# A change to a kernel

A Trainium2 kernel in raw Bass. Each change is traced through the code before it is run; then its result is given, and at the end why.

## The inputs

The reference program's inputs, by name, type and shape:

~~~text
L0_attn_x: float32 [8, 256, 128]
L0_attn_Wq: float32 [128, 128]
L0_attn_Wk: float32 [128, 128]
L0_attn_Wv: float32 [128, 128]
L0_attn_Wo: float32 [128, 128]
L0_attn_lq1: float32 [8]
L0_attn_lk1: float32 [8]
L0_attn_lq2: float32 [8]
L0_attn_lk2: float32 [8]
L0_ffn_Wr: float32 [128, 8]
L0_ffn_br: float32 [8]
L0_ffn_W1: float32 [8, 128, 512]
L0_ffn_b1: float32 [8, 512]
L0_ffn_g1: float32 [8, 512]
L0_ffn_be1: float32 [8, 512]
L0_ffn_W2: float32 [8, 512, 128]
L0_ffn_b2: float32 [8, 128]
L0_ffn_g2: float32 [8, 128]
L0_ffn_be2: float32 [8, 128]
~~~

## The kernel

This version passes the check below. Parts that the changes do not touch are left out, as marked.

~~~python
from contextlib import ExitStack
import math
import concourse.bass as bass
from concourse import mybir
F32 = mybir.dt.float32
BF16 = mybir.dt.bfloat16
I32 = mybir.dt.int32
U32 = mybir.dt.uint32
ALU = mybir.AluOpType
ACT = mybir.ActivationFunctionType
X = mybir.AxisListType.X
P = 128
BATCH, SEQ, DIM = 8, 256, 128
TOK = BATCH * SEQ
TT = TOK // P
# ... lines 16 to 21 stand in the diff
VD = DIM // HEADS
SLOTS, MAXSLOT = 8, 6
LAMBDA_INIT = 0.8 - 0.6 * math.exp(-0.3 * 6)
GUARD = 2.0 ** 60
A_STEPS, B_STEPS, D_STEPS = 10, 5, 5
PACK = 8
def experts(eng, eid, n, count):
    v = eng.value_load(eid[0:1, bass.ds(n, 1)], min_val=0, max_val=NE ** PACK - 1)
    return [(v >> (3 * k)) & (NE - 1) for k in range(count)]
class Steps:
    def __init__(self, eng, sem):
        self.eng, self.sem, self.n = eng, sem, 0
    def __call__(self, ins):
        ins.then_inc(self.sem, 1)
        self.n += 1
        self.eng.wait_ge(self.sem, self.n)
class LoopSteps:
    def __init__(self, eng, sem):
        self.eng, self.sem, self.base, self.n = eng, sem, 0, 0
    def start(self, base):
        self.base, self.n = base, 0
    def __call__(self, ins):
        ins.then_inc(self.sem, 1)
        self.n += 1
        self.eng.wait_ge(self.sem, self.base + self.n)
def build(nc, x, Wq, Wk, Wv, Wo, lq1, lk1, lq2, lk2, Wr, br, W1, b1, g1, be1, W2, b2, g2, be2, out, stages=("f1", "at", "f2")):
    with ExitStack() as ctx:
        def sb(name, shape, dt=F32):
# ... lines 50 to 59 stand in the diff
        xn = sb("xn", [P, TT, DIM])
        w1s = sb("w1s", [P, NE * FF])
        w2s = sb("w2s", [P, NE, FC, DIM])
        w2c = sb("w2c", [P, NE * FC * DIM])
        wrs = sb("wrs", [P, NE])
        rows = sb("rows", [96, P])
        cols = sb("cols", [P, 96])
# ... lines 67 to 73 stand in the diff
        b1p = sb("b1p", [3, NE * FF], BF16)
        ident = sb("ident", [P, P])
        ones = sb("ones", [P, P])
        mean_w = sb("mean_w", [P, P])
        ones16 = sb("ones16", [P, P], BF16)
        before = sb("before", [P, P], BF16)
        eps_c = sb("eps_c", [P, 1])
# ... lines 81 to 88 left out
        mv = sb("mv", [P, TT, 2])
# ... lines 90 to 94 left out
        oh = sb("oh", [P, TOPK, TT, NE])
        m12 = sb("m12", [P, TOPK, TT])
        mw = sb("mw", [P, TT])
        picked = sb("picked", [P, TT, NE], BF16)
        gate = sb("gate", [P, TOPK, TT])
        gden = sb("gden", [P, TT])
# ... lines 101 to 104 left out
        tri = sb("tri", [P, NE, NE])
        rank = sb("rank", [P, TT, NE])
        posf = sb("posf", [P, TOPK * TT])
        posi = sb("posi", [P, TOPK * TT], I32)
# ... lines 109 to 115 stand in the diff
        slot_f = sb("slot_f", [P, 40])
        slot_i = sb("slot_i", [P, 40], U32)
        slot_u = sb("slot_u", [P, 40], U32)
        dest_f = sb("dest_f", [P, 40])
        dest_u = sb("dest_u", [P, 40], U32)
        ecmp = sb("ecmp", [1, 48, NE])
        eidf = sb("eidf", [1, 48])
# ... lines 123 to 142 stand in the diff
        s_ld_w = sem("s_ld_w")
        s_ld_w2 = sem("s_ld_w2")
        s_ld_w1 = sem("s_ld_w1")
        s_bc = sem("s_bc")
        s_ld_a = sem("s_ld_a")
        s_lam = sem("s_lam")
        s_const = sem("s_const")
        s_pool = sem("s_pool")
        s_dve = sem("s_dve")
        s_cols = sem("s_cols")
        s_colc = sem("s_colc")
        s_b1 = sem("s_b1")
        s_b1d = sem("s_b1d")
        s_w2g = sem("s_w2g")
        s_mean = sem("s_mean")
# ... lines 158 to 163 stand in the diff
        mask_k = sb("mask_k", [P, P], BF16)
        neg_half = sb("neg_half", [P, 32])
        wrow = sb("wrow", [P, 4, DIM])
        wqkvo = sb("wqkvo", [P, 4, DIM])
# ... lines 168 to 171 left out
        neg_lam = sb("neg_lam", [P, 1])
        ast = sb("ast", [P, 2, 6])
        amv = sb("amv", [P, 2, 2])
        ave = sb("ave", [P, 2])
# ... lines 176 to 189 stand in the diff
        mx = sb("mx", [P, 2 * SUB])
        mpart = sb("mpart", [P, 2, P], BF16)
        prob = sb("prob", [P, 2, 2, 3 * P])
        rsum = sb("rsum", [P, 2, SUB])
        ow = sb("ow", [P, 2, SUB, VD])
        od = sb("od", [P, 2, HEADS, VD])
        osq = sb("osq", [P, 2, HEADS, VD])
        oms = sb("oms", [P, 2 * HEADS])
        orr = sb("orr", [P, 2 * HEADS])
        vnew = sb("vnew", [P, 2, DIM])
        oT = sb("oT", [P, 2 * P])
# ... lines 201 to 217 stand in the diff
                    sp.wait_ge(S[f"yld{b % 2}"], b // 2 * 32)
                for k in range(TOPK):
                    sp.dma_start(yk[:, k, 2 * b:2 * b + 2, :], rows_k[:, k, 2 * b:2 * b + 2, :]).then_inc(S[f"yld{b % 2}"], 16)
            if last:
                for b in range(BATCH):
                    sp.wait_ge(S["comb"], 2 * b + 2)
                    sp.dma_start(out[b].rearrange("(u p) d -> p u d", p=P), xs[:, 2 * b:2 * b + 2, :]).then_inc(s_out, 16)
        def moe_gpsimd(pool, S):
            pool.wait_ge(S["xnst"], 16)
            pool.wait_ge(S["slot"], 1)
            def gather(n, u):
# ... lines 229 to 250 stand in the diff
                act.wait_ge(S["xnTp"], g + 1)
                if g:
                    act.wait_ge(S["lgp"], g)
# ... lines 254 to 299 stand in the diff
                pe.wait_ge(S["xn"], 4 * g + 4)
                if g >= 2:
                    pe.wait_ge(S["xnTc"], g - 1)
                for j in range(4):
                    last = pe.transpose(bank[g % 2][:, j * P:(j + 1) * P], xn[:, 4 * g + j, :], ident[:])
                last.then_inc(S["xnTp"], 1)
                pe.wait_ge(S["xnTc"], g + 1)
# ... lines 307 to 309 left out
                last.then_inc(S["lgp"], 1)
            pe.wait_ge(S["picked"], 1)
# ... lines 312 to 318 left out
            for t in range(TT):
                last = pe.matmul(bank[4][:, 0:NE], ones16[:], picked[:, t, :], start=(t == 0), stop=(t == TT - 1))
            last.then_inc(S["rankp"], 1)
            for c in range(TOPK * TT):
                if c % 8 == 0:
                    pe.wait_ge(S["oh"], c // 8 + 1)
                last = pe.matmul(bank[5][:, 0:80], oh_lo[:, c, :], oh_hi[:, c, :, :], start=(c == 0), stop=(c == TOPK * TT - 1))
            last.then_inc(S["slotp"], 1)
            pe.wait_ge(S["eid"], 1)
# ... lines 328 to 382 stand in the diff
            for t in range(TT):
                dve.bn_stats(stats[:, t, :], xs[:, t, :]).then_inc(S["lstep"], 1)
            for t in range(TT):
                dve.wait_ge(S["lstep"], t + 1)
                dve.bn_aggr(mv[:, t, :], stats[:, t, :]).then_inc(S["mv"], 1)
            dve.wait_ge(S["sd"], 1)
            step(dve.reciprocal(rstd[:], sdev[:]))
            for t in range(TT):
                dve.tensor_scalar(xn[:, t, :], xs[:, t, :], mv[:, t, 0:1], rstd[:, t:t + 1],
                                  ALU.subtract, ALU.mult).then_inc(S["xn"], 1)
            dve.wait_ge(S["lgp"], 4)
# ... lines 394 to 405 left out
            dve.tensor_tensor(picked[:], oh[:, 0], oh[:, 1], ALU.add).then_inc(S["picked"], 1)
            dve.tensor_tensor(mw[:], m12[:, 1, :], m12[:, 0, :], ALU.subtract).then_inc(S["top"], 1)
            dve.wait_ge(S["rankp"], 1)
# ... lines 409 to 423 left out
            for q in range(4):
# ... lines 425 to 431 left out
                dve.tensor_scalar(oh_hi[:, c, 1, :], oh_hi[:, c, 1, :], row_id[:], None, ALU.mult).then_inc(S["oh"], 1)
# ... lines 433 to 443 left out
            ins.then_inc(S["eid"], 1)
            dve.wait_ge(S["slotp"], 1)
            step(dve.tensor_copy(slot_t[:], bank[5][:, 40:80]))
            step(dve.scalar_tensor_tensor(slot_f[:], bank[5][:, 0:40], float(P), slot_t[:], ALU.mult, ALU.add))
            step(dve.tensor_scalar(slot_i[:], slot_f[:], float(TOK - 1), None, ALU.add))
            dve.tensor_scalar(slot_u[:], slot_i[:], TOK - 1, None, ALU.bitwise_and).then_inc(S["slot"], 1)
            step(dve.scalar_tensor_tensor(dest_f[:], slot_f[:], 0.0, spare[:], ALU.is_equal, ALU.mult))
            dve.tensor_tensor(dest_u[:], dest_f[:], slot_f[:], ALU.add).then_inc(S["dest"], 1)
# ... lines 452 to 515 stand in the diff
                for t in (2 * b, 2 * b + 1):
                    if k:
                        dve.wait_ge(S["pcomb"], t + 1)
                    dve.scalar_tensor_tensor(xs[:, t, :], yk[:, k, t, :], gate[:, k, t:t + 1], xs[:, t, :], ALU.mult, ALU.add
                                             ).then_inc(S["comb" if k else "pcomb"], 1)
        def turns(eng, turn):
            for t in range(3):
                turn(t, t % 2)
            with eng.Fori(0, (BATCH - 3) // 2) as i:
                for u in range(2):
                    turn(i * 2 + (3 + u), (3 + u) % 2)
            for t in range(BATCH - 1, BATCH + 3):
                turn(t, t % 2)
        def stages_of(t):
# ... lines 530 to 535 stand in the diff
                hold_pool(S["pcomb"], b * 2 + 1)
                pool.tensor_tensor(ysum[:], y[:, 0], y[:, 1], ALU.add).then_inc(S["pcomb"], 1)
                hold_pool(S["pcomb"], b * 2 + 2)
                x2 = xs[:, bass.ds(b * 2, 2), :]
                pool.tensor_tensor(x2, x2, ysum[:], ALU.add).then_inc(S["comb"], 1)
            def hold_pool(semaphore, n):
                pool.wait_ge(semaphore, n)
                pool.tensor_tensor(gpad[:, 1:2], eps_c[0:1, :], eps_c[0:1, :], ALU.add)
            def turn(t, par):
# ... lines 545 to 548 left out
                if D_:
                    pool.wait_ge(A["msq"], t - 2)
                    pool.tensor_tensor(orr[:], oms[:], neg_half[:, 0:2 * HEADS], ALU.pow).then_inc(A["rms"], 1)
# ... lines 552 to 555 left out
        def att_scalar(act):
# ... lines 557 to 559 left out
            act.copy(wqkvo[:, 1:3], bank[7][:, P:3 * P].rearrange("p (a b) -> p a b", a=2)).then_inc(A["wTc"], 1)
            act.wait_ge(A["lam"], 1)
            act.activation(lam_e[:], lam_s[:], ACT.Exp).then_inc(A["lame"], 1)
            def turn(t, par):
# ... lines 564 to 569 left out
                def expo(g):
                    act.wait_ge(A["st"], c * 8 + g + 1)
# ... lines 572 to 581 left out
                if C_:
                    act.wait_ge(A["mTp"], c + 1)
                    act.copy(mxT[:], bank[1][:, 0:3 * P // 2].bitcast(BF16)).then_inc(A["mTc"], 1)
# ... lines 585 to 591 left out
                if A_:
                    act.wait_ge(A["xTp"], t + 1)
                    act.copy(axT[:], bank[1][:, 0:2 * P]).then_inc(A["xTc"], 1)
# ... lines 595 to 597 left out
                if A_:
                    for u in range(2):
# ... lines 600 to 603 left out
                        act.copy(qk[:, :, u, :], o[:, 0:2 * DIM].rearrange("p (a b) -> p a b", a=2)).then_inc(A["qkv"], 1)
                        act.copy(vnew[:, u, :], o[:, 2 * DIM:3 * DIM]).then_inc(A["vc"], 1)
# ... lines 606 to 609 left out
                if D_:
                    act.wait_ge(A["oTp"], d + 1)
                    act.copy(oT[:], bank[1][:, 0:2 * P]).then_inc(A["oTc"], 1)
                if C_:
                    expo(6)
                    expo(7)
                if A_:
                    turned(kT, bank[2][:], "k", 0, t, par)
# ... lines 618 to 623 stand in the diff
            pe.wait_ge(A["wTc"], 1)
            def turn8(src, u, dst):
                for hp in range(HEADS):
# ... lines 627 to 629 left out
            def turn(t, par):
# ... lines 631 to 664 left out
                def values(g):
# ... lines 666 to 669 left out
                    at = dict(tile_position=(0, 32 * (g % 4)))
# ... lines 671 to 738 left out
        def att_vector(dve, step):
            dve.wait_ge(s_ld_a, 80)
            step(dve.tensor_tensor(lam_p[:], lam_in[:, 0:4:2, :], lam_in[:, 1:4:2, :], ALU.mult))
            dve.tensor_reduce(lam_s[:], lam_p[:], X, ALU.add).then_inc(A["lam"], 1)
# ... lines 743 to 747 left out
            def statistics(a):
                for u in range(2):
                    dve.bn_stats(ast[:, u, :], xs[:, bass.ds(a * 2 + u, 1), :]).then_inc(A["astep"], 1)
                    a_step.n += 1
                dve.wait_ge(A["astep"], a_step.base + a_step.n)
                dve.memset(hold[:, 0:1], 0.0)
                for u in range(2):
                    dve.bn_aggr(amv[:, u, :], ast[:, u, :]).then_inc(A["astep"], 1)
                    a_step.n += 1
                dve.wait_ge(A["astep"], a_step.base + a_step.n)
                dve.tensor_scalar(ave[:], amv[:, :, 1], EPS, None, ALU.add).then_inc(A["var"], 1)
            def norm(a):
                dve.wait_ge(A["rs"], a + 1)
                for u in range(2):
# ... lines 762 to 768 stand in the diff
                    a_step(dve.tensor_scalar(qk2, qk2, GUARD, -GUARD, ALU.min, ALU.max))
                a_step(dve.tensor_copy(part[:, j], qk2))
                if j < 2:
                    a_step(dve.tensor_tensor(qk2, qk2, part[:, j], ALU.subtract))
            def pieces(a):
                if not (isinstance(a, int) and a == 0):
# ... lines 775 to 802 left out
            def weigh(d):
# ... lines 804 to 808 left out
                second = rsum[:].rearrange("p u (j s g) -> p (u j) s g", s=2, g=4)[:, :, 1, :]
# ... lines 810 to 836 left out
                    dve.wait_ge(sems["f1"]["comb"], t + 1)
# ... lines 838 to 874 left out
                    assert b_step.n == B_STEPS, b_step.n
                if D_:
                    assert d_step.n == D_STEPS, d_step.n
# ... lines 878 to 884 stand in the diff
            step(dve.tensor_tensor(b1lo[:], b1lo[:], b1hi[:, 1, :], ALU.subtract))
            dve.tensor_copy(b1hi[:, 2, :], b1lo[:]).then_inc(s_b1, 1)
            w2cv = w2c[:].rearrange("p (a c d) -> p a c d", a=NE, c=FC)
            dve.wait_ge(s_b2m, 1)
            for h in range(2):
                step(dve.tensor_copy(b2p[:, 512 * h:512 * h + 512], bank[6 + h][:]))
            dve.sem_inc(s_b2c, 1)
# ... lines 892 to 901 left out
        def weights_tensor(pe):
            pe.wait_ge(s_colc, 1)
            pe.wait_ge(s_ld_w2, 16)
            for h in range(2):
                for a in range(4):
                    e = 4 * h + a
                    o = bank[6 + h][:, a * DIM:(a + 1) * DIM]
                    for c in range(FC):
                        j = 32 + e * FC + c
# ... lines 911 to 916 stand in the diff
                for c in range(FC):
                    last = pe.matmul(bank[1 + h][:].rearrange("p (a d) -> p a d", d=DIM), mean_w[:],
                                     w2cv[:, 4 * h:4 * h + 4, c, :], start=(c == 0), stop=(c == FC - 1))
# ... lines 920 to 924 left out
        def _(sp):
            sp.dma_start(xs[:], x.rearrange("b (u p) d -> p (b u) d", p=P)).then_inc(s_ld_x, 16)
            sp.dma_start(wrs[:], Wr).then_inc(s_ld_w, 16)
            sp.dma_start(rows[0:32, :], g1.rearrange("a (c p) -> (a c) p", p=P)).then_inc(s_ld_w, 16)
            sp.dma_start(rows[32:64, :], be1.rearrange("a (c p) -> (a c) p", p=P)).then_inc(s_ld_w, 16)
# ... lines 930 to 935 stand in the diff
                sp.dma_start(wrow[:, j, :], w).then_inc(s_ld_a, 16)
            sp.wait_ge(s_b1, 1)
            for j in range(3):
                sp.dma_start(b1p[j:j + 1, :], b1hi[:, j, :]).then_inc(s_b1d, 16)
            for k in sems:
                moe_sync(sp, sems[k], k == list(sems)[-1])
            sp.wait_ge(s_out, 16 * BATCH)
        @block.gpsimd
        def _(pool):
            st = Steps(pool, s_pool)
            st(pool.memset(ones[:], 1.0))
            pool.affine_select(out=ident[:], in_=ones[:], compare_op=ALU.is_equal, fill=0.0, base=0,
                               pattern=[[-1, P]], channel_multiplier=1).then_inc(s_const, 1)
            pool.memset(mean_w[:], 1.0 / FF).then_inc(s_const, 1)
            pool.memset(eps_c[:], EPS).then_inc(s_const, 1)
            st(pool.memset(ones16[:], 1.0))
            pool.affine_select(out=before[:], in_=ones16[:], compare_op=ALU.is_gt, fill=0.0, base=0,
                               pattern=[[1, P]], channel_multiplier=-1).then_inc(s_const, 1)
            st(pool.memset(e_lt[:], 1.0))
            pool.affine_select(out=e_lt[:], in_=e_lt[:], compare_op=ALU.is_gt, fill=0.0, base=0,
                               pattern=[[1, NE], [-1, NE]], channel_multiplier=0).then_inc(s_const, 1)
            io = dict(channel_multiplier=0, allow_small_or_imprecise_dtypes=True)
            pool.iota(first_w[:], pattern=[[-1, NE]], base=NE, **io).then_inc(s_const, 1)
            pool.iota(lo_iota[:], pattern=[[1, P]], base=0, **io).then_inc(s_const, 1)
            pool.iota(tile_iota[:], pattern=[[1, 48]], base=0, **io).then_inc(s_const, 1)
            pool.iota(tcol[:], pattern=[[TT, TOPK], [1, TT]], base=0, **io).then_inc(s_const, 1)
            pool.iota(spare[:], pattern=[[P, 40]], base=1 + TOPK * TOK, channel_multiplier=1, allow_small_or_imprecise_dtypes=True).then_inc(s_const, 1)
            pool.iota(row_id[:], pattern=[[0, 1]], base=1, channel_multiplier=1, allow_small_or_imprecise_dtypes=True).then_inc(s_const, 1)
# ... lines 964 to 966 left out
            pool.affine_select(out=mask_k[:], in_=mask_q[:], compare_op=ALU.is_ge, fill=-BIG, base=0,
                               pattern=[[1, P]], channel_multiplier=-1).then_inc(s_const, 1)
            pool.wait_ge(s_const, 12)
            pool.affine_select(out=mask_q[:], in_=mask_q[:], compare_op=ALU.is_ge, fill=-BIG, base=0,
                               pattern=[[-1, P]], channel_multiplier=1).then_inc(s_const, 1)
# ... lines 972 to 976 left out
            st(pool.affine_select(out=sel2[:], in_=sel2[:], compare_op=ALU.is_ge, fill=0.0, base=0,
                                  pattern=[[-64, 2], [-3, HEADS]], channel_multiplier=1))
            st(pool.affine_select(out=sel2[:], in_=sel2[:], compare_op=ALU.is_ge, fill=0.0, base=2,
                                  pattern=[[64, 2], [3, HEADS]], channel_multiplier=-1))
            pool.tensor_tensor(sel[:], sel2[:, 0, :], sel2[:, 1, :], ALU.add).then_inc(s_const, 1)
            st(pool.memset(vaug[:], 0.0))
            pool.memset(vaug[:, :, :, :, VD:VD + 1], 1.0).then_inc(s_const, 1)
# ... lines 984 to 991 stand in the diff
            for h in range(2):
                pool.tensor_tensor(w2c[:].rearrange("p (a d) -> p a d", d=DIM)[:, 16 * h:16 * h + 16, :],
                                  w2s[:, 4 * h:4 * h + 4].rearrange("p a c d -> p (a c) d"),
# ... lines 995 to 1000 stand in the diff
            att_gpsimd(pool, sems["f1"])
            moe_gpsimd(pool, sems["f2"])
        @block.scalar
# ... lines 1004 to 1013 stand in the diff
                att_tensor(pe) if k == "at" else moe_tensor(pe, sems[k], n == 0)
        @block.vector
        def _(dve):
# ... lines 1017 to 1019 left out
            moe_vector(dve, sems["f1"], step, True)
            att_vector(dve, step)
            moe_vector(dve, sems["f2"], step, False)
            for b in range(BATCH):
                combine_vector(dve, sems["f2"], b)
# ... lines 1025 to 1028 left out
def kernel(**inputs):
# ... lines 1030 to 1035 left out
    for name in _INS:
        a = _np.ascontiguousarray(inputs[name])
        arrays[f"in_{name}_dram"] = a
        args.append(nc.dram_tensor(f"in_{name}_dram", a.shape, _mybir.dt.from_np(a.dtype), kind="ExternalInput").ap())
    args.append(nc.dram_tensor("out_0_dram", (BATCH, SEQ, DIM), F32, kind="ExternalOutput").ap())
# ... lines 1041 to 1043 left out
~~~

## The check

Each version is built for the chip and then run in the instruction-level simulator with its race detector on. The run must end, and the outputs must be finite and agree with the reference within bounds. A version can fail by a data race, a semaphore race, a deadlock, NaN or inf, wrong values, a read of memory that it has not written, or a refusal by the build. The simulator fills memory that was never written with NaN and refuses most reads of bytes that still belong to an earlier tile.

## Change 1, to the kernel above

~~~diff
--- before.py
+++ after.py
@@ -16,6 +16,7 @@
 NE, TOPK, FF = 8, 2, 512
 FC = FF // P
 SLOT_TILES = TOPK * TOK // P + NE - 1
+PAIRS = (SLOT_TILES + 1) // 2
 EPS = 1e-5
 BIG = 3.0e38
 HEADS, HD, SUB = 8, 8, 16
@@ -50,10 +51,9 @@
             return ctx.enter_context(nc.sbuf_tensor(name, shape, dt))
         def sem(name):
             return ctx.enter_context(nc.semaphore(name))
-        bank = [ctx.enter_context(nc.psum_tensor(f"bank{i}", [P, 512], F32)) for i in range(3)]
-        quad = ctx.enter_context(nc.psum_tensor("quad", [P, 4, 512], F32))
-        bank += [quad[:, i, :] for i in range(4)]
-        bank.append(ctx.enter_context(nc.psum_tensor("bank7", [P, 512], F32)))
+        banks = ctx.enter_context(nc.psum_tensor("bank", [P, 8, 512], F32))
+        bank = [banks[:, i, :] for i in range(8)]
+        quad = banks[:, 3:7, :]
         xn_dram = nc.dram_tensor("xn_scratch", [TOK, DIM], F32).ap()
         y_dram = nc.dram_tensor("y_scratch", [1 + TOPK * TOK + 40 * P, DIM], F32).ap()
         xs = sb("xs", [P, TT, DIM])
@@ -67,7 +67,14 @@
         b2row = sb("b2row", [1, NE * DIM])
         b2p = sb("b2p", [P, NE * DIM])
         g2b = sb("g2b", [P, NE * DIM])
-        be2b = sb("be2b", [P, NE * DIM])
+        be2r = sb("be2r", [NE, DIM])
+        be2p = sb("be2p", [P, DIM])
+        rep8 = sb("rep8", [NE, P])
+        own_t = sb("own_t", [P, TT])
+        be2x = sb("be2x", [P, TT, DIM])
+        gmix = sb("gmix", [P, TOPK, TT, NE])
+        gsum = sb("gsum", [P, TT * NE])
+        gsT = sb("gsT", [P, P])
         brb = sb("brb", [P, NE])
         b1lo = sb("b1lo", [32, P])
         b1hi = sb("b1hi", [32, 3, P], BF16)
@@ -109,7 +116,8 @@
         hi_i = sb("hi_i", [P, TOPK * TT], I32)
         hi_f = sb("hi_f", [P, TOPK * TT])
         lo_f = sb("lo_f", [P, TOPK * TT])
-        oh_lo = sb("oh_lo", [P, TOPK * TT, P], BF16)
+        wide16 = sb("wide16", [P, 2 * HEADS * 2 * P], BF16)
+        oh_lo = wide16[:].rearrange("p (a e) -> p a e", e=P)
         oh_hi = sb("oh_hi", [P, TOPK * TT, 2, 40], BF16)
         tcol = sb("tcol", [P, TOPK * TT])
         slot_t = sb("slot_t", [P, 40])
@@ -123,20 +131,21 @@
         epk = sb("epk", [1, 2, 40])
         eid = sb("eid", [1, 40], I32)
         xg = sb("xg", [P, 4, DIM])
-        xT = sb("xT", [P, 2, P])
-        hh = sb("hh", [P, 2, FF])
-        hT = sb("hT", [P, 2, FF])
-        st1 = sb("st1", [P, 2, 6])
-        mv1 = sb("mv1", [P, 2, 2])
-        sd1 = sb("sd1", [P, 2, 1])
-        r1 = sb("r1", [P, 2, 1])
-        yy = sb("yy", [P, 2, DIM])
-        st2 = sb("st2", [P, 2, 6])
-        mv2 = sb("mv2", [P, 2, 2])
-        sd2 = sb("sd2", [P, 2, 1])
-        r2 = sb("r2", [P, 2, 1])
-        yz = sb("yz", [P, 2, DIM])
-        yo = sb("yo", [P, 2, DIM])
+        xT = sb("xT", [P, 2, 2, P])
+        wide32 = sb("wide32", [P, 2 * 2 * FF])
+        hh = wide32[:].rearrange("p (u j f) -> p u j f", u=2, j=2)
+        hT = sb("hT", [P, 2, 2, FF])
+        st1 = sb("st1", [P, 2, 2, 6])
+        mv1 = sb("mv1", [P, 2, 2, 2])
+        sd1 = sb("sd1", [P, 2, 2])
+        r1 = sb("r1", [P, 2, 2])
+        yy = sb("yy", [P, 2, 2, DIM])
+        st2 = sb("st2", [P, 2, 2, 6])
+        mv2 = sb("mv2", [P, 2, 2, 2])
+        sd2 = sb("sd2", [P, 2, 2])
+        r2 = sb("r2", [P, 2, 2])
+        yz = sb("yz", [P, 2, 2, DIM])
+        yo = sb("yo", [P, 2, 2, DIM])
         yk = sb("yk", [P, TOPK, TT, DIM])
         ysum = sb("ysum", [P, 2, DIM])
         s_ld_x = sem("s_ld_x")
@@ -158,6 +167,9 @@
         s_w2c = sem("s_w2c")
         s_b2m = sem("s_b2m")
         s_b2c = sem("s_b2c")
+        s_be2m = sem("s_be2m")
+        s_be2c = sem("s_be2c")
+        s_be2x = sem("s_be2x")
         s_out = sem("s_out")
         ident16 = sb("ident16", [P, P], BF16)
         mask_q = sb("mask_q", [P, P], BF16)
@@ -176,14 +188,14 @@
         ars = sb("ars", [P, 2])
         axn = sb("axn", [P, 2, DIM])
         axT = sb("axT", [P, 2 * P])
-        qk = sb("qk", [P, 2, 2, DIM])
-        part = sb("part", [P, 3, 2, 2 * DIM], BF16)
+        qk = hT[:, 0, 0, :].rearrange("p (a u d) -> p a u d", a=2, u=2)
+        part = hT[:, 1].bitcast(BF16).rearrange("p j f -> p (j f)")[:, 0:3 * 4 * DIM].rearrange("p (j w e) -> p j w e", j=3, w=2)
         q6 = sb("q6", [P, 2 * SUB, SLOTS, HD], BF16)
         k6 = sb("k6", [P, 2 * SUB, SLOTS, HD], BF16)
         vaug = sb("vaug", [P, 2, 2, HEADS, 32])
         oTs = sb("oTs", [P, 2, 2, 2 * P])
-        kT = sb("kT", [P, 2, HEADS, 2 * P], BF16)
-        qT = sb("qT", [P, 2, HEADS, 2 * P], BF16)
+        kT = wide16[:].rearrange("p (u g e) -> p u g e", u=2, g=HEADS)
+        qT = wide32[:].bitcast(BF16).rearrange("p (u g e) -> p u g e", u=2, g=HEADS)
         mxT = sb("mxT", [P, 3 * P], BF16)
         sel = sb("sel", [P, HEADS], BF16)
         sel2 = sb("sel2", [P, 2, HEADS])
@@ -201,17 +213,17 @@
         a_names = ("wT wTc lam lame var rs xn xTp xTc proj qkv vc kcopy kTp kTc qTp qTc s smax mparts mTp mTc "
                    "st prob o oTv ot ow msq rms onorm oTp oTc res x2 vaug astep bstep dstep").split()
         A = {n: sem(f"at_{n}") for n in a_names}
-        names = ("mv sd xn xnst xnTp xnTc lgp top gexp gate picked rankp oh slotp slot eid "
+        names = ("mv sd xn xnst xnTp xnTc lgp top gexp picked rankp oh slotp slot eid "
                  "xg0 xg1 xg2 xg3 xTp xTc h relu bn mv1 sq1 hTp hTc A ya mv2 sq2 yz yf yst0 yst1 "
-                 "dest yld0 yld1 pcomb comb lstep").split()
+                 "dest yld0 yld1 pcomb comb lstep gsum gTp gTc be2 be2a").split()
         sems = {k: {n: sem(f"{k}_{n}") for n in names} for k in stages if k != "at"}
         block = ctx.enter_context(nc.Block())
         NCONST = 17
         def moe_sync(sp, S, last):
             sp.wait_ge(S["xn"], TT)
             sp.dma_start(xn_dram.rearrange("(t p) d -> p t d", p=P), xn[:]).then_inc(S["xnst"], 16)
-            sp.wait_ge(S["yst0"], 16 * ((SLOT_TILES + 1) // 2))
-            sp.wait_ge(S["yst1"], 16 * (SLOT_TILES // 2))
+            sp.wait_ge(S["yst0"], 16 * PAIRS)
+            sp.wait_ge(S["yst1"], 16 * (SLOT_TILES - PAIRS))
             rows_k = y_dram[1:1 + TOPK * TOK, :].rearrange("(k t p) d -> p k t d", k=TOPK, p=P)
             for b in range(BATCH):
                 if b >= 2:
@@ -229,22 +241,25 @@
                 pool.indirect_dma_start(out=xg[:, u, :], out_offset=None, in_=xn_dram,
                                         in_offset=bass.IndirectOffsetOnAxis(ap=slot_u[:, n:n + 1], axis=0)
                                         ).then_inc(S[f"xg{u}"], 16)
-            def store(n, u):
-                pool.wait_ge(S["yf"], n + 1)
-                pool.indirect_dma_start(out=y_dram, out_offset=bass.IndirectOffsetOnAxis(ap=dest_u[:, n:n + 1], axis=0),
-                                        in_=yo[:, u, :], in_offset=None).then_inc(S[f"yst{u}"], 16)
+            def store(p, j):
+                pool.wait_ge(S["yf"], p + 1)
+                pool.indirect_dma_start(out=y_dram, out_offset=bass.IndirectOffsetOnAxis(ap=dest_u[:, 2 * p + j:2 * p + j + 1], axis=0),
+                                        in_=yo[:, p % 2, j, :], in_offset=None).then_inc(S[f"yst{p % 2}"], 16)
+            tiles = [range(min(2, SLOT_TILES - 2 * p)) for p in range(PAIRS)]
             for n in range(4):
                 gather(n, n)
             pool.wait_ge(S["dest"], 1)
-            for n in range(SLOT_TILES):
-                if n + 4 < SLOT_TILES:
-                    pool.wait_ge(S["xTp"], n + 1)
-                    gather(n + 4, n % 4)
-                if n >= 2:
-                    store(n - 2, n % 2)
-            store(SLOT_TILES - 2, 1)
-            store(SLOT_TILES - 1, 0)
-        def moe_scalar(act, S):
+            for p in range(PAIRS):
+                if p + 2 < PAIRS:
+                    pool.wait_ge(S["xTp"], p + 1)
+                    for j in tiles[p + 2]:
+                        gather(2 * p + 4 + j, 2 * (p % 2) + j)
+                if p >= 1:
+                    for j in tiles[p - 1]:
+                        store(p - 1, j)
+            for j in tiles[PAIRS - 1]:
+                store(PAIRS - 1, j)
+        def moe_scalar(act, S, first):
             act.wait_ge(S["mv"], TT)
             act.activation(sdev[:], mv[:, :, 1], ACT.Sqrt, bias=eps_c[:]).then_inc(S["sd"], 1)
             for g in range(4):
@@ -254,46 +269,62 @@
                 act.copy(xnT[:], bank[g % 2][:].rearrange("p (a b) -> p a b", a=4)).then_inc(S["xnTc"], 1)
             act.wait_ge(S["top"], 1)
             act.activation(gden[:], mw[:], ACT.Exp).then_inc(S["gexp"], 1)
-            def copy_xT(m, u):
+            if first:
+                act.wait_ge(s_be2m, 1)
+                act.copy(be2p[:], bank[0][:, 0:DIM]).then_inc(s_be2c, 1)
+            act.wait_ge(S["gTp"], 1)
+            act.copy(gsT[:], bank[6][:, 0:P]).then_inc(S["gTc"], 1)
+            def copy_xT(m, u, k=2):
                 act.wait_ge(S["xTp"], m + 1)
                 if not (isinstance(m, int) and m < 2):
                     act.wait_ge(S["h"], m - 1)
-                act.copy(xT[:, u, :], bank[0][:, 0:P]).then_inc(S["xTc"], 1)
-            def relu(m, u):
+                act.copy(xT[:, u, 0:k, :], bank[0][:, 0:k * P].rearrange("p (j e) -> p j e", j=k)).then_inc(S["xTc"], 1)
+            def relu(m, u, k=2):
                 act.wait_ge(S["h"], m + 1)
                 if not (isinstance(m, int) and m < 2):
                     act.wait_ge(S["hTp"], m - 1)
                     act.wait_ge(S["bn"], m - 1)
-                act.activation(hh[:, u, :], bank[1 + u][:], ACT.Relu).then_inc(S["relu"], 1)
-            def sqrt1(m, u):
+                act.activation(hh[:, u, 0:k, :], banks[:, 1 + 2 * u:1 + 2 * u + k, :], ACT.Relu).then_inc(S["relu"], 1)
+            def sqrt1(m, u, k=2):
                 act.wait_ge(S["mv1"], m + 1)
-                act.activation(sd1[:, u, :], mv1[:, u, 1:2], ACT.Sqrt, bias=eps_c[:]).then_inc(S["sq1"], 1)
-            def sqrt2(m, u):
+                act.activation(sd1[:, u, 0:k], mv1[:, u, 0:k, 1], ACT.Sqrt, bias=eps_c[:]).then_inc(S["sq1"], 1)
+            def sqrt2(m, u, k=2):
                 act.wait_ge(S["mv2"], m + 1)
-                act.activation(sd2[:, u, :], mv2[:, u, 1:2], ACT.Sqrt, bias=eps_c[:]).then_inc(S["sq2"], 1)
-            def body(n, u, do_x=True, do_h=True, lag=True):
+                act.activation(sd2[:, u, 0:k], mv2[:, u, 0:k, 1], ACT.Sqrt, bias=eps_c[:]).then_inc(S["sq2"], 1)
+            def finish(m, u, k=2):
+                act.wait_ge(S["yz"], m + 1)
+                if not (isinstance(m, int) and m < 2):
+                    act.wait_ge(S[f"yst{u}"], (m - u) * 16)
+                for j in range(k):
+                    last = act.activation(yo[:, u, j, :], yz[:, u, j, :], ACT.Copy, scale=r2[:, u, j:j + 1])
+                last.then_inc(S["yf"], 1)
+            def body(n, u, kx=2, kh=2, k=2, lag=True):
                 act.wait_ge(S["hTp"], n + 1)
                 if not (isinstance(n, int) and n < 2):
                     act.wait_ge(S["A"], n - 1)
-                act.copy(hT[:, u, :], bank[3 + u][:]).then_inc(S["hTc"], 1)
-                if do_x:
-                    copy_xT(n + 2, u)
-                sqrt1(n, u)
-                if do_h:
-                    relu(n + 1, 1 - u)
+                act.copy(hT[:, u, 0:k, :], banks[:, 5:5 + k, :]).then_inc(S["hTc"], 1)
+                if kx:
+                    copy_xT(n + 2, u, kx)
+                sqrt1(n, u, k)
                 if lag:
                     sqrt2(n - 1, 1 - u)
+                if kh:
+                    relu(n + 1, 1 - u, kh)
+                if lag:
+                    finish(n - 1, 1 - u)
             copy_xT(0, 0)
             copy_xT(1, 1)
             relu(0, 0)
             body(0, 0, lag=False)
             body(1, 1)
-            with act.Fori(1, (SLOT_TILES - 3) // 2) as i:
+            with act.Fori(1, PAIRS // 2 - 2) as i:
                 for u in range(2):
                     body(i * 2 + u, u)
-            for n in range(SLOT_TILES - 3, SLOT_TILES):
-                body(n, n % 2, do_x=n + 2 < SLOT_TILES, do_h=n + 1 < SLOT_TILES)
-            sqrt2(SLOT_TILES - 1, (SLOT_TILES - 1) % 2)
+            left = [min(2, max(0, SLOT_TILES - 2 * p)) for p in range(PAIRS + 2)]
+            for n in range(PAIRS - 4, PAIRS):
+                body(n, n % 2, kx=left[n + 2], kh=left[n + 1], k=left[n])
+            sqrt2(PAIRS - 1, (PAIRS - 1) % 2, left[PAIRS - 1])
+            finish(PAIRS - 1, (PAIRS - 1) % 2, left[PAIRS - 1])
         def moe_tensor(pe, S, first):
             pe.wait_ge(s_const, NCONST)
             for g in range(4):
@@ -328,55 +359,70 @@
             if first:
                 weights_tensor(pe)
                 pe.wait_ge(s_ld_w1, 16)
+            pe.wait_ge(S["gsum"], 1)
+            pe.wait_ge(s_b2c, 1)
+            pe.transpose(bank[6][:, 0:P], gsum[:], ident[:]).then_inc(S["gTp"], 1)
+            pe.wait_ge(S["gTc"], 1)
+            pe.wait_ge(s_be2x, 1)
+            for q in range(4):
+                pe.matmul(bank[3 + q][:], gsT[:], be2x[:, 4 * q:4 * q + 4, :], start=True, stop=True).then_inc(S["be2"], 1)
             pe.wait_ge(s_w2c, 2)
             pe.wait_ge(s_b1d, 48)
             pe.wait_ge(s_b2c, 1)
-            def turn_x(m, i, q):
-                pe.wait_ge(S[f"xg{q}"], i * 16 + 16)
+            def turn_x(m, i, u, k=2):
                 if not (isinstance(m, int) and m == 0):
                     pe.wait_ge(S["xTc"], m)
-                pe.transpose(bank[0][:, 0:P], xg[:, q, :], ident[:]).then_inc(S["xTp"], 1)
-            def hidden(m, u, e):
+                for j in range(k):
+                    pe.wait_ge(S[f"xg{2 * u + j}"], i * 16 + 16)
+                    last = pe.transpose(bank[0][:, j * P:j * P + P], xg[:, 2 * u + j, :], ident[:])
+                last.then_inc(S["xTp"], 1)
+            def hidden(m, u, es):
                 pe.wait_ge(S["xTc"], m + 1)
                 if not (isinstance(m, int) and m < 2):
                     pe.wait_ge(S["relu"], m - 1)
-                pe.matmul(bank[1 + u][:], ones16[0:3, :], b1p[:, bass.ds(e * FF, FF)], start=True, stop=False)
-                pe.matmul(bank[1 + u][:], xT[:, u, :], w1s[:, bass.ds(e * FF, FF)], start=False, stop=True).then_inc(S["h"], 1)
-            def turn_h(n, u):
+                for j, e in enumerate(es):
+                    pe.matmul(bank[1 + 2 * u + j][:], ones16[0:3, :], b1p[:, bass.ds(e * FF, FF)], start=True, stop=False)
+                    last = pe.matmul(bank[1 + 2 * u + j][:], xT[:, u, j, :], w1s[:, bass.ds(e * FF, FF)], start=False, stop=True)
+                last.then_inc(S["h"], 1)
+            def turn_h(n, u, k=2):
                 pe.wait_ge(S["relu"], n + 1)
                 if not (isinstance(n, int) and n == 0):
                     pe.wait_ge(S["hTc"], n)
-                for c in range(FC):
-                    last = pe.transpose(bank[3 + u][:, c * P:c * P + P], hh[:, u, c * P:(c + 1) * P], ident[:])
+                for j in range(k):
+                    for c in range(FC):
+                        last = pe.transpose(bank[5 + j][:, c * P:c * P + P], hh[:, u, j, c * P:(c + 1) * P], ident[:])
                 last.then_inc(S["hTp"], 1)
-            def second(n, u, e):
+            def second(n, u, es):
                 pe.wait_ge(S["hTc"], n + 1)
-                if not (isinstance(n, int) and n < 2):
-                    pe.wait_ge(S["ya"], n - 1)
-                for c in range(FC):
-                    last = pe.matmul(bank[5 + u][:, 0:DIM], hT[:, u, c * P:(c + 1) * P],
-                                     w2c[:, bass.ds(e * (FC * DIM) + c * DIM, DIM)], start=(c == 0), stop=(c == FC - 1))
+                if not (isinstance(n, int) and n < 1):
+                    pe.wait_ge(S["ya"], n)
+                for j, e in enumerate(es):
+                    for c in range(FC):
+                        last = pe.matmul(bank[7][:, j * DIM:(j + 1) * DIM], hT[:, u, j, c * P:(c + 1) * P],
+                                         w2c[:, bass.ds(e * (FC * DIM) + c * DIM, DIM)], start=(c == 0), stop=(c == FC - 1))
                 last.then_inc(S["A"], 1)
-            def body(n, i, q, e, do_x=True, do_h=True):
-                turn_h(n, q % 2)
-                if do_x:
-                    turn_x(n + 2, i + (q + 2) // 4, (q + 2) % 4)
-                if do_h:
-                    hidden(n + 1, 1 - q % 2, e[1])
-                second(n, q % 2, e[0])
+            def body(n, i, u, e, kx=2, kh=2, k=2):
+                turn_h(n, u, k)
+                if kx:
+                    turn_x(n + 2, i + 1, u, kx)
+                if kh:
+                    hidden(n + 1, 1 - u, e[2:2 + kh])
+                second(n, u, e[0:k])
             turn_x(0, 0, 0)
             turn_x(1, 0, 1)
-            e = experts(pe, eid, 0, 5)
-            hidden(0, 0, e[0])
-            for n in range(4):
-                body(n, 0, n, e[n:])
-            with pe.Fori(1, (SLOT_TILES - 3) // 4) as i:
-                e = experts(pe, eid, i * 4, 5)
-                for q in range(4):
-                    body(i * 4 + q, i, q, e[q:])
-            e = experts(pe, eid, SLOT_TILES - 3, 3)
-            for n in range(SLOT_TILES - 3, SLOT_TILES):
-                body(n, n // 4, n % 4, e[n - SLOT_TILES + 3:], do_x=n + 2 < SLOT_TILES, do_h=n + 1 < SLOT_TILES)
+            e = experts(pe, eid, 0, 6)
+            hidden(0, 0, e[0:2])
+            pe.wait_ge(S["be2a"], 4)
+            for n in range(2):
+                body(n, 0, n, e[2 * n:])
+            with pe.Fori(1, PAIRS // 2 - 2) as i:
+                e = experts(pe, eid, i * 4, 6)
+                for u in range(2):
+                    body(i * 2 + u, i, u, e[2 * u:])
+            left = [min(2, max(0, SLOT_TILES - 2 * p)) for p in range(PAIRS + 2)]
+            e = experts(pe, eid, 2 * PAIRS - 8, 7)
+            for n in range(PAIRS - 4, PAIRS):
+                body(n, n // 2, n % 2, e[2 * (n - PAIRS + 4):], kx=left[n + 2], kh=left[n + 1], k=left[n])
         def moe_vector(dve, S, step, first):
             if first:
                 dve.wait_ge(s_ld_x, 16)
@@ -452,64 +498,83 @@
             dve.wait_ge(S["gexp"], 1)
             step(dve.tensor_scalar(m12[:, 0, :], gden[:], 2.0, 2.0, ALU.mult, ALU.add))
             step(dve.reciprocal(gate[:, 0, :], m12[:, 0, :]))
-            dve.tensor_tensor(gate[:, 1, :], gate[:, 0, :], gden[:], ALU.mult).then_inc(S["gate"], 1)
+            step(dve.tensor_tensor(gate[:, 1, :], gate[:, 0, :], gden[:], ALU.mult))
+            for k in range(TOPK):
+                step(dve.tensor_tensor(gmix[:, k], oh[:, k], gate[:, k, :, None].to_broadcast([P, TT, NE]), ALU.mult))
+            dve.tensor_tensor(gsum[:], gmix[:, 0].rearrange("p t a -> p (t a)"), gmix[:, 1].rearrange("p t a -> p (t a)"),
+                              ALU.add).then_inc(S["gsum"], 1)
             if first:
                 weights_vector(dve, step)
+            for q in range(4):
+                dve.wait_ge(S["be2"], q + 1)
+                x4 = xs[:, 4 * q:4 * q + 4, :]
+                dve.tensor_tensor(x4, x4, bank[3 + q][:].rearrange("p (t d) -> p t d", t=4), ALU.add).then_inc(S["be2a"], 1)
             ls = LoopSteps(dve, S["lstep"])
             PER = 4
-            def stats1(m, u):
+            def stats1(m, u, k=2):
                 dve.wait_ge(S["relu"], m + 1)
                 if not (isinstance(m, int) and m < 2):
                     dve.wait_ge(S["sq1"], m - 1)
-                dve.bn_stats(st1[:, u, :], hh[:, u, :]).then_inc(S["bn"], 1)
+                for j in range(k):
+                    last = dve.bn_stats(st1[:, u, j, :], hh[:, u, j, :])
+                last.then_inc(S["bn"], 1)
                 dve.wait_ge(S["bn"], m + 1)
                 dve.memset(hold[:, 0:1], 0.0)
-                dve.bn_aggr(mv1[:, u, :], st1[:, u, :]).then_inc(S["mv1"], 1)
-            def y_part(m, u, e):
+                for j in range(k):
+                    last = dve.bn_aggr(mv1[:, u, j, :], st1[:, u, j, :])
+                last.then_inc(S["mv1"], 1)
+            def y_part(m, u, es):
+                k = len(es)
                 ls.start(m * PER + TT)
                 dve.wait_ge(S["sq1"], m + 1)
-                ls(dve.reciprocal(r1[:, u, :], sd1[:, u, :]))
+                ls(dve.reciprocal(r1[:, u, 0:k], sd1[:, u, 0:k]))
                 dve.wait_ge(S["A"], m + 1)
-                dve.scalar_tensor_tensor(yy[:, u, :], bank[5 + u][:, 0:DIM], r1[:, u, :],
-                                         b2p[:, bass.ds(e * DIM, DIM)], ALU.mult, ALU.add).then_inc(S["ya"], 1)
+                for j, e in enumerate(es):
+                    last = dve.scalar_tensor_tensor(yy[:, u, j, :], bank[7][:, j * DIM:(j + 1) * DIM], r1[:, u, j:j + 1],
+                                                    b2p[:, bass.ds(e * DIM, DIM)], ALU.mult, ALU.add)
+                last.then_inc(S["ya"], 1)
                 dve.wait_ge(S["ya"], m + 1)
-                ls(dve.tensor_scalar(yy[:, u, :], yy[:, u, :], 0.0, None, ALU.max))
-                dve.bn_stats(st2[:, u, :], yy[:, u, :]).then_inc(S["lstep"], 1)
+                ls(dve.tensor_scalar(yy[:, u, 0:k, :], yy[:, u, 0:k, :], 0.0, None, ALU.max))
+                for j in range(k):
+                    last = dve.bn_stats(st2[:, u, j, :], yy[:, u, j, :])
+                last.then_inc(S["lstep"], 1)
                 dve.wait_ge(S["lstep"], m * PER + TT + 3)
                 dve.memset(hold[:, 1:2], 0.0)
-                dve.bn_aggr(mv2[:, u, :], st2[:, u, :]).then_inc(S["mv2"], 1)
-            def y_norm(m, u, e):
+                for j in range(k):
+                    last = dve.bn_aggr(mv2[:, u, j, :], st2[:, u, j, :])
+                last.then_inc(S["mv2"], 1)
+            def y_norm(m, u, es):
+                k = len(es)
                 ls.base, ls.n = m * PER + TT, 3
-                dve.wait_ge(S["mv2"], m + 1)
-                dve.scalar_tensor_tensor(yz[:, u, :], yy[:, u, :], mv2[:, u, 0:1], g2b[:, bass.ds(e * DIM, DIM)],
-                                         ALU.subtract, ALU.mult).then_inc(S["yz"], 1)
                 dve.wait_ge(S["sq2"], m + 1)
-                ls(dve.reciprocal(r2[:, u, :], sd2[:, u, :]))
                 if not (isinstance(m, int) and m < 2):
-                    dve.wait_ge(S[f"yst{u}"], (m - u) * 8)
-                dve.scalar_tensor_tensor(yo[:, u, :], yz[:, u, :], r2[:, u, :], be2b[:, bass.ds(e * DIM, DIM)],
-                                         ALU.mult, ALU.add).then_inc(S["yf"], 1)
-            def body(n, u, e=None, do_h=True):
-                if e is not None:
-                    y_part(n - 1, 1 - u, e)
-                if do_h:
-                    stats1(n + 1, 1 - u)
-                if e is not None:
-                    y_norm(n - 1, 1 - u, e)
+                    dve.wait_ge(S["yf"], m - 1)
+                dve.reciprocal(r2[:, u, 0:k], sd2[:, u, 0:k]).then_inc(S["lstep"], 1)
+                for j, e in enumerate(es):
+                    last = dve.scalar_tensor_tensor(yz[:, u, j, :], yy[:, u, j, :], mv2[:, u, j, 0:1], g2b[:, bass.ds(e * DIM, DIM)],
+                                                    ALU.subtract, ALU.mult)
+                last.then_inc(S["yz"], 1)
+            def body(n, u, es=None, kh=2):
+                if es is not None:
+                    y_part(n - 1, 1 - u, es)
+                    y_norm(n - 1, 1 - u, es)
+                if kh:
+                    stats1(n + 1, 1 - u, kh)
+            left = [min(2, max(0, SLOT_TILES - 2 * p)) for p in range(PAIRS + 2)]
             stats1(0, 0)
-            e = experts(dve, eid, 0, 3)
+            e = experts(dve, eid, 0, 2)
             body(0, 0)
-            for n in range(1, 4):
-                body(n, n % 2, e[n - 1])
-            with dve.Fori(1, (SLOT_TILES - 3) // 4) as i:
-                e = experts(dve, eid, i * 4 - 1, 4)
-                for q in range(4):
-                    body(i * 4 + q, q % 2, e[q])
-            e = experts(dve, eid, SLOT_TILES - 4, 4)
-            for n in range(SLOT_TILES - 3, SLOT_TILES):
-                body(n, n % 2, e[n - SLOT_TILES + 3], do_h=n + 1 < SLOT_TILES)
-            y_part(SLOT_TILES - 1, 0, e[3])
-            y_norm(SLOT_TILES - 1, 0, e[3])
+            body(1, 1, e)
+            with dve.Fori(1, PAIRS // 2 - 2) as i:
+                e = experts(dve, eid, i * 4 - 2, 4)
+                for u in range(2):
+                    body(i * 2 + u, u, e[2 * u:2 * u + 2])
+            e = experts(dve, eid, 2 * PAIRS - 10, 8)
+            for n in range(PAIRS - 4, PAIRS):
+                body(n, n % 2, e[2 * (n - PAIRS + 4):2 * (n - PAIRS + 4) + 2], kh=left[n + 1])
+            e = experts(dve, eid, SLOT_TILES - 1, 1)
+            y_part(PAIRS - 1, (PAIRS - 1) % 2, e)
+            y_norm(PAIRS - 1, (PAIRS - 1) % 2, e)
         def combine_vector(dve, S, b):
             dve.wait_ge(S[f"yld{b % 2}"], 32 * (b // 2) + 32)
             for k in range(TOPK):
@@ -530,6 +595,8 @@
             return [not isinstance(t, int) or 0 <= t - k < BATCH for k in range(4)]
         def att_gpsimd(pool, S):
             def combine(b, par):
+                if isinstance(b, int) and b == 0:
+                    pool.wait_ge(S["be2a"], 4)
                 hold_pool(S[f"yld{par}"], (b - par) * 16 + 32)
                 y = yk[:, :, bass.ds(b * 2, 2), :]
                 pool.tensor_tensor(y, y, gate[:, :, bass.ds(b * 2, 2)][:, :, :, None].to_broadcast([P, TOPK, 2, DIM]), ALU.mult).then_inc(S["pcomb"], 1)
@@ -618,6 +685,7 @@
             turns(act, turn)
         def att_tensor(pe):
             pe.wait_ge(s_ld_a, 80)
+            pe.wait_ge(sems["f1"]["ya"], PAIRS)
             for j in range(4):
                 last = pe.transpose(bank[7][:, j * P:(j + 1) * P], wrow[:, j, :], ident[:])
             last.then_inc(A["wT"], 1)
@@ -762,7 +830,7 @@
                     last = dve.tensor_scalar(axn[:, u, :], xs[:, bass.ds(a * 2 + u, 1), :].rearrange("p a e -> p (a e)"),
                                              amv[:, u, 0:1], ars[:, u:u + 1], ALU.subtract, ALU.mult)
                 last.then_inc(A["xn"], 1)
-            qk2 = qk[:].rearrange("p a u e -> p a (u e)")
+            qk2 = qk.rearrange("p a u e -> p a (u e)")
             def split(a, j):
                 if j == 0:
                     dve.wait_ge(A["qkv"], a * 2 + 2)
@@ -878,7 +946,7 @@
             turns(dve, turn)
             dve.wait_ge(A["x2"], BATCH)
         def weights_vector(dve, step):
-            dve.wait_ge(s_ld_w, 16 * 6)
+            dve.wait_ge(s_ld_w, 16 * 7)
             step(dve.tensor_copy(b1hi[:, 0, :], b1s[:]))
             step(dve.tensor_tensor(b1lo[:], b1s[:], b1hi[:, 0, :], ALU.subtract))
             step(dve.tensor_copy(b1hi[:, 1, :], b1lo[:]))
@@ -911,6 +979,8 @@
                         pe.matmul(o, cols[:, j:j + 1].to_broadcast([P, P]), w2s[:, e, c, :], start=(c == 0), stop=False)
                     last = pe.matmul(o, ones[0:1, :], b2row[:, e * DIM:(e + 1) * DIM], start=False, stop=True)
             last.then_inc(s_b2m, 1)
+            pe.matmul(bank[0][:, 0:DIM], rep8[:], be2r[:], start=True, stop=True
+                      ).then_inc(s_be2m, 1)
             w2cv = w2c[:].rearrange("p (a c d) -> p a c d", a=NE, c=FC)
             for h in range(2):
                 pe.wait_ge(s_w2g, h + 1)
@@ -930,6 +1000,7 @@
             sp.dma_start(rows[64:96, :], b1.rearrange("a (c p) -> (a c) p", p=P)).then_inc(s_ld_w, 16)
             sp.dma_start(b1s[:], b1.rearrange("a (c p) -> (a c) p", p=P)).then_inc(s_ld_w, 16)
             sp.dma_start(b2row[:], b2.rearrange("(o a) d -> o (a d)", o=1)).then_inc(s_ld_w, 16)
+            sp.dma_start(be2r[:], be2).then_inc(s_ld_w, 16)
             sp.dma_start(w2s[:].rearrange("p a c d -> p (a c) d"), W2.rearrange("a (c p) d -> p (a c) d", p=P)).then_inc(s_ld_w2, 16)
             sp.dma_start(w1s[:].rearrange("p (a f) -> p a f", a=NE), W1.rearrange("a p f -> p a f")).then_inc(s_ld_w1, 16)
             for j, w in enumerate((Wq, Wk, Wv, Wo)):
@@ -984,8 +1055,12 @@
             pool.wait_ge(s_const, 16)
             pool.dma_start(brb[:], br.rearrange("(o a) -> o a", o=1).to_broadcast([P, NE])).then_inc(s_bc, 16)
             pool.dma_start(g2b[:], g2.rearrange("(o a) d -> o (a d)", o=1).to_broadcast([P, NE * DIM])).then_inc(s_bc, 16)
-            pool.dma_start(be2b[:], be2.rearrange("(o a) d -> o (a d)", o=1).to_broadcast([P, NE * DIM])).then_inc(s_bc, 16)
-            pool.wait_ge(s_bc, 48)
+            st(pool.tensor_copy(rep8[:].rearrange("p (t a) -> p t a", a=NE), ident[0:NE, None, 0:NE].to_broadcast([NE, TT, NE])))
+            st(pool.affine_select(out=own_t[:], in_=ones[:, 0:TT], compare_op=ALU.is_ge, fill=0.0, base=0,
+                                  pattern=[[-NE, TT]], channel_multiplier=1))
+            st(pool.affine_select(out=own_t[:], in_=own_t[:], compare_op=ALU.is_ge, fill=0.0, base=NE - 1,
+                                  pattern=[[NE, TT]], channel_multiplier=-1))
+            pool.wait_ge(s_bc, 32)
             pool.memset(gden[:], 0.0).then_inc(s_const, 1)
             pool.wait_ge(s_colc, 1)
             pool.wait_ge(s_ld_w2, 16)
@@ -995,6 +1070,9 @@
                                   cols[:, 16 * h:16 * h + 16, None].to_broadcast([P, 16, DIM]), ALU.mult).then_inc(s_w2g, 1)
             for j, w in enumerate((lq1, lk1, lq2, lk2)):
                 pool.dma_start(lam_in[:, j, :], w.rearrange("(o a) -> o a", o=1).to_broadcast([P, HD])).then_inc(s_lam, 16)
+            pool.wait_ge(s_be2c, 1)
+            pool.tensor_tensor(be2x[:], be2p[:, None, :].to_broadcast([P, TT, DIM]), own_t[:, :, None].to_broadcast([P, TT, DIM]),
+                               ALU.mult).then_inc(s_be2x, 1)
             pool.wait_ge(s_lam, 64)
             pool.memset(gpad[:, 0:1], 0.0).then_inc(s_ld_a, 16)
             moe_gpsimd(pool, sems["f1"])
@@ -1004,10 +1082,10 @@
         def _(act):
             act.wait_ge(s_const, NCONST)
             for k in stages:
-                att_scalar(act) if k == "at" else moe_scalar(act, sems[k])
+                att_scalar(act) if k == "at" else moe_scalar(act, sems[k], k == stages[0])
         @block.tensor
         def _(pe):
-            pe.wait_ge(s_ld_w, 16 * 6)
+            pe.wait_ge(s_ld_w, 16 * 7)
             pe.wait_ge(s_const, NCONST)
             pe.transpose(bank[6][:, 0:96], rows[:], ident[0:96, 0:96]).then_inc(s_cols, 1)
             for n, k in enumerate(stages):
~~~

### Trace

1. Hunks in order.
- `PAIRS` = (39+1)//2 = 20, with `SLOT_TILES` = 2·2048/128+7 = 39.
- PSUM becomes one tensor `banks` [P,8,512]; `quad` = banks 3..6.
- `be2b` is replaced by `be2r`, `be2p`, `rep8`, `own_t`, `be2x`, `gmix`, `gsum`, `gsT`.
- `wide16` holds `oh_lo` and `kT`; `wide32` holds `hh` and `qT`; `hT` holds `qk` and `part`; loop buffers gain a pair axis.
- New semaphores `s_be2m/c/x`, `gsum gTp gTc be2 be2a`; `gate` is dropped.
- `moe_sync`: `yst0`/`yst1` totals.
- `moe_gpsimd`: gathers and stores per pair.
- `moe_scalar`: `be2p`, `gsT` copies, `finish` writes `yo`, relu over banks 1+2u.., `hT` from banks 5,6.
- `moe_tensor`: `gsum` transpose into bank 6, be2 matmuls into banks 3..6, pair loop, `second` into bank 7.
- `moe_vector`: `gmix`, `gsum`, `xs` += banks 3..6, pair loop, `y_norm` before `stats1`.
- Attention: `be2a` wait on GpSimd, `ya` wait on PE, `qk2`.
- Weights: `s_ld_w` 112, `rep8` matmul into bank 0, `s_bc` 32, `be2x`.

2. Store counts. Pairs 0..18 hold 2 tiles, pair 19 holds 1. `yst0` gets pairs 0,2,..,18: 20 stores = 16·`PAIRS`. `yst1` gets 9·2+1 = 19 = 39−20. Both totals match `moe_sync`. In `finish`, `(m - u) * 16` for m=2,u=0 is 32, both stores of pair 0; m=19,u=1 gives 288 = 9 pairs·32. Can stores of pair m fill that count early? `store` waits `yf` ≥ m+1, which `finish(m)` itself gives, so only earlier pairs count.

3. Gathers. Initial n=0..3 fill slots 0..3. p=0 refills slots 0,1 with tiles 4,5 after `xTp` ≥ 1, the transposes of pair 0. p=17 gathers only tile 38 into slot 2. `turn_x(19, 9, 1, 1)` (from n=17, i=17//2+1=9) waits `xg2` ≥ 160: pairs 1,3,..,19 give ten gathers. `turn_x(2, 1, 0)` waits `xg0`, `xg1` ≥ 32. The counts agree.

4. Loop ranges. `Fori(1, 8)` gives n=2..15; the tail runs 16..19. `left` ends 2,1,0,0. PE experts at 32, count 7: tiles 32..38; n=18 uses `e[4:]`, `e[2:3]` = tile 38; n=19 uses `e[6:]`. DVE at i·4−2: i=1 gives tiles 2,3 for pair 1... body(2) does `y_part(1)` with tiles 2,3, correct. The tail at 30 gives pairs 15..18; the last call loads tile 38. Counts stay ≤ `PACK` = 8.

5. Is there a cycle in the reordered loops? DVE order: stats1(0), stats1(1), y_part(0), y_norm(0), stats1(2). ACT body(1): `hTc`, `xTc`(3), sqrt1(1), sqrt2(0), relu(2), finish(0). sqrt2(0) needs `mv2` from y_part(0), needing `sq1`≥1 and `A`≥1 from PE body(0). PE body(1): turn_h(1), turn_x(3), hidden(2), second(1) waiting `ya`≥1; all satisfiable. relu(2) needs `bn`≥1, `hTp`≥1. y_norm(2) needs `yf`≥1 from finish(0). Before the loop: ACT waits `s_be2m` (PE `weights_tensor`, after `s_b2m`), PE waits `s_b2c` (DVE `weights_vector`, after `gsum`), then `gTc`, then `s_be2x` (GpSimd after `s_be2c`, after `s_w2g` and the lam DMAs). No wait points backwards.

6. PSUM banks. Bank 0: `rep8` matmul after earlier `xnTc` reads, which PE has waited on; `turn_x(0)` overwrites it after PE waited `gTc`, which ACT issues after the `be2p` copy, and also after `s_be2x` ← `s_be2c`. Bank 6: `b2p` copy precedes `s_b2c`; the `gsum` transpose follows it; be2 q=3 follows `gTc`. Bank 5: q=2 overwrites slot results; DVE read them in stepped instructions before `gsum`. Banks 3,4 rank reads precede `gsum` on DVE as well. `hidden(0,0)` uses banks 1,2 after `s_w2c`≥2; `pe.wait_ge(S["be2a"], 4)` precedes turn_h(0) on bank 5 and hidden(1) on banks 3,4. Bank 7: `second(n)` waits `ya`≥n; j=1 `start=True` comes after group j=0 finished, and the Trainium skill, PSUM — Partial Sum Buffer, says that clears bits only, so the data of j=0 stays. Banks 5,6 single-buffered: `hTc`≥n guards them. Attention's bank-7 transposes wait `ya`≥20.

7. Same-engine reads in `y_norm`. The old `dve.wait_ge(S["mv2"], m + 1)` is gone, but `sq2`≥m+1 comes from ACT, which waited `mv2`≥m+1, so `mv2` and `yy` are ordered. Now `r2`: `dve.reciprocal(r2...).then_inc(S["lstep"], 1)` with no wait, read by ACT `finish` after `yz`≥m+1 only. The increment sits on a later DVE instruction; the Trainium skill, PSUM — Partial Sum Buffer, gives VectorE's queue as strict FIFO, so the later completion covers the earlier write, as with the other `last.then_inc` groups. Overwriting `r2`,`yz` waits `yf`≥m−1. `lstep` per pair: two `ls`, one bn_stats, one reciprocal = 4 = `PER`. Can the wait for m·4+TT+1 be met early? The reciprocal of the prior `y_norm` makes m·4+TT; the next increment is the stepped one, in queue order, so the count is exact.

8. The `xs` add. `xs` was read by DVE `bn_stats` and `tensor_scalar` long before, with stepped waits between. In f2, `att_vector` ends on `A["x2"]`≥BATCH. Later writers: f1 combine on GpSimd waits `be2a`≥4. f2 `combine_vector` follows on DVE after waits that chain through `yld`, stores, `yf`, `A`, and PE's `be2a` wait. `gate` is now covered by `step`, and GpSimd reads it after `be2a`.

9. Values. `gsum`[p,(t a)] = Σk oh·gate; `gsT`[(t a),p]. `rep8`[a,(t a')] = δ, so `be2p`[(t a),d] = be2[a,d]. `own_t`: p−8t ≥ 0 and 7+8t−p ≥ 0, so t = p//8. Output [p,t',d] = Σa gsum[p,t',a]·be2[a,d], equal to the gated bias removed from `yo`. `yo` = yz·r2 through a Copy with a pointer scale; the Trainium skill does not say this is refused.

10. Aliases. Sizes: `wide16` 4096 = 32·128 = 2·8·256. `wide32` 8 KiB = `qT` 4096 bf16. `part` takes 1536 of 2048 bf16 in `hT[:,1]`. Ordering into attention: `kT` writes on ACT come long after the slot matmuls. `qT` overwrites `hh`, read by PE turn_h(19) and DVE stats1(19); ACT passed `hTp`≥20 and `mv1`≥20 before. `qk` in `hT[:,0]`: ACT passed `yz`≥20, implying `A`≥20. `part` is DVE-written after `A`≥20. Into f2: DVE waits `x2`≥8, and every f2 write chains from there. The body of `turned` and of the attention stages is left out.

11. Space. Added bytes per partition: `be2x` 8192, small be2 buffers about 3.6 KiB, doubled loop tiles about 13 KiB; removed `be2b` 4096, `kT`+`qT` 16384, `qk` 2048, `part` 3072. The net is near zero. Semaphores: +3 global, +4 per stage, 11 in all; printed lists give about 20+36+74 = 130.

12. GpSimd neighbours. `rep8` reads `ident` after `s_const`≥16; `own_t` steps wait. The `s_const` 17 increment follows, and PE waits `NCONST` before using `rep8`. `be2r` is the seventh `s_ld_w` DMA, matching 112.

13. Weighing. No certain fault appears. The riskiest new access is ACT reading `r2` in `finish`, closed only by `act.wait_ge(S["yz"], m + 1)` through DVE queue order; next come the pointer-scale Copy at build and the aliases against unprinted attention code. The forecast is a pass.

Verdict before the run: it passes the check (chance of passing: 62 in 100).

### Result

The version passed the check. It also gave the right result on a Trainium2 chip.

## Why change 1 passed

A near version failed with a data race:

~~~text
PsumBankConflict: PSUM bank conflict (core 0): DVE READ(bank) and the earlier PE WRITE(bank) both use PSUM bank 7, partitions 0-31, and nothing orders them: the earlier instruction is PE instruction #585 and engine DVE is only synchronized with PE instructions through #581.
Prior Instruction I-2692 :  PE Matmult out=[dt.float32@bank_set+3968:[[4096, 128], [1, 128]]] in=[dt.float32@ident_set:[[128, 128], [1, 128]], dt.float32@wrow_set+384:[[512, 128], [1, 128]]] start_tensor_calc=True stop_tensor_calc=True is_transpose=True tile_size=(128, 128) tile_position=(0, 0)  update:S[at_wT]++1
[cut]
~~~

From that version to this one:

~~~diff
--- before.py
+++ after.py
@@ -686,4 +686,5 @@
         def att_tensor(pe):
             pe.wait_ge(s_ld_a, 80)
+            pe.wait_ge(sems["f1"]["ya"], PAIRS)
             for j in range(4):
                 last = pe.transpose(bank[7][:, j * P:(j + 1) * P], wrow[:, j, :], ident[:])
~~~

The exposed place is the hand-over of PSUM bank 7 from the f1 expert loop to attention. The change moves `second` from `bank[5 + u]` to `bank[7]`, which `y_part` reads on DVE after `S["A"]`. PE leaves `second(19)` with no wait on that read and enters `att_tensor`, whose four `wrow` transposes fill bank 7. The line `pe.wait_ge(sems["f1"]["ya"], PAIRS)` holds them until `ya` = 20, which is given by the f1 loop's last DVE read of bank 7.

The near version lacks only that line. Its message names I-2692 writing `bank_set+3968` = 7·512 + 384 from `wrow_set+384`, with `at_wT`: the j = 3 transpose. DVE is synchronized through #581 and the write is #585, which fits four transposes after the last matmul of `second(19)`. The DVE reader is cut from the message; it is likely `y_part(19)` on columns 0:128.

The rule comes from the Trainium skill, PSUM — Partial Sum Buffer, and the message agrees: two engines in one bank × quadrant need a semaphore even on disjoint columns. The j = 0 transpose also overwrites the columns being read, so harm on a chip is likely (not run).

The original kernel has the same transposes without this wait. There `second` wrote banks 5 and 6, the printed loop wrote no bank 7, and the printed DVE read of bank 7, the `b2p` copy, was ordered by `s_b2c`.

The trace in hindsight. Step 6 decided it: "Attention's bank-7 transposes wait `ya`≥20". Step 13 ranked `r2` as riskiest and left bank 7 out.

Step 11 is false twice, without effect. "20+36+74 = 130" recounts to 23 + 39 + 2·47 = 156. "about 13 KiB" of doubled tiles is 12,448 bytes, about 12.2 KiB.

Step 6's rank reads of banks 3 and 4 and step 10's aliases rested on left-out lines. Step 7 inferred completion order from a FIFO queue, which the cited page does not state.

The build accepted the pointer-scale Copy. The simulator flagged neither `r2` nor the aliases. The chip run was right, which proves no ordering.

To carry over. When a change moves a loop's matmul output to another PSUM bank, find the next phase's first PE write to that bank and check that it is ordered after the other engine's last read, as here by a wait on that read's semaphore at the final count.
